# A change to a kernel

A Trainium2 kernel in Tile for eight cores. Each change is traced through the code before it is run; then its result is given, and at the end why.

## The inputs

From the reference program:

~~~python
kernel_name = 'mk_prb_d1_jaxref_r4_805a1b'
_drawn_inputs = setup_float32
def setup_float32(seed: int=0):
    np.random.seed(seed)
    _w = jnp.asarray
    def _L0_attn_setup():
        import jax, jax.numpy as jnp
        import numpy as np
        E, H, W = (256, 16, 64)
        D = E // H
        def _rmsnorm(t, w):
            eps = jnp.finfo(t.dtype).eps
            return t * jax.lax.rsqrt(jnp.mean(t * t, axis=-1, keepdims=True) + eps) * w
        key = jax.random.key(0)
        ks = jax.random.split(key, 11)
        B, T = (2, 512)
        s = 1.0 / np.sqrt(E)
        return {'x': jax.random.normal(ks[0], (B, T, E), jnp.float32), 'wq': jax.random.normal(ks[1], (E, E), jnp.float32) * s, 'bq': jnp.zeros((E,), jnp.float32), 'wk': jax.random.normal(ks[2], (E, E), jnp.float32) * s, 'bk': jnp.zeros((E,), jnp.float32), 'wv': jax.random.normal(ks[3], (E, E), jnp.float32) * s, 'bv': jnp.zeros((E,), jnp.float32), 'wo': jax.random.normal(ks[4], (E, E), jnp.float32) * s, 'bo': jnp.zeros((E,), jnp.float32), 'qn_w': jnp.ones((D,), jnp.float32), 'kn_w': jnp.ones((D,), jnp.float32)}
    _L0_attn_in = _L0_attn_setup()
    def _L0_ffn_setup():
        import jax, jax.numpy as jnp
        import numpy as np
        B, T, D, FF, E, TOP_K = (8, 512, 256, 1024, 8, 2)
        key = jax.random.key(0)
        kx, kr, k1, k2 = jax.random.split(key, 4)
        x = jax.random.normal(kx, (B, T, D), dtype=jnp.float32)
        Wr = jax.random.normal(kr, (E, D), dtype=jnp.float32) * 0.02
        W1 = jax.random.normal(k1, (E, D, FF), dtype=jnp.float32) * 0.02
        W2 = jax.random.normal(k2, (E, FF, D), dtype=jnp.float32) * 0.02
        return {'x': x, 'Wr': Wr, 'W1': W1, 'W2': W2}
    _L0_ffn_in = _L0_ffn_setup()
    _d = {'L0_attn_x': _L0_attn_in['x'], 'L0_attn_wq': _L0_attn_in['wq'], 'L0_attn_bq': _L0_attn_in['bq'], 'L0_attn_wk': _L0_attn_in['wk'], 'L0_attn_bk': _L0_attn_in['bk'], 'L0_attn_wv': _L0_attn_in['wv'], 'L0_attn_bv': _L0_attn_in['bv'], 'L0_attn_wo': _L0_attn_in['wo'], 'L0_attn_bo': _L0_attn_in['bo'], 'L0_attn_qn_w': _L0_attn_in['qn_w'], 'L0_attn_kn_w': _L0_attn_in['kn_w'], 'L0_ffn_Wr': _L0_ffn_in['Wr'], 'L0_ffn_W1': _L0_ffn_in['W1'], 'L0_ffn_W2': _L0_ffn_in['W2']}
    _x0 = _d['L0_attn_x']
    _d['L0_attn_x'] = jax.random.normal(jax.random.fold_in(jax.random.key(0), 1), (8, 1024, 256), dtype=_x0.dtype)
    del _x0
    return _d
def setup_float32(seed=0):
    import zlib
    import numpy as np
    out = dict(_drawn_inputs(seed))
    spreads = {'L0_attn_bq': (0.0, 0.479),
     'L0_attn_bk': (0.0, 0.8),
     'L0_attn_bv': (0.0, 0.1),
     'L0_attn_bo': (0.0, 0.1),
     'L0_attn_qn_w': (1.0, 0.6),
     'L0_attn_kn_w': (1.0, 0.2)}
    factors = {}
    for name, (base, spread) in spreads.items():
        noise = np.random.default_rng([zlib.crc32(name.encode()), seed]).standard_normal(out[name].shape)
        drawn = base * np.exp(spread * noise) if base else spread * noise
        out[name] = jnp.asarray(drawn.astype(out[name].dtype))
    for name, factor in factors.items():
        out[name] = (out[name] * factor).astype(out[name].dtype)
    return out
def setup_inputs():
    return {k: jnp.asarray(v).astype(jnp.bfloat16) for k, v in setup_float32(0).items()}
~~~

## The kernel

This version passes the check below. Lines that stand in the diff are not repeated here, as marked.

~~~python
import numpy as np
from contextlib import ExitStack
from concourse import mybir, bass
from concourse.libnrt import PhysicalAddress, get_dma_mask_from_physical, logical_to_physical_core_id
BF = mybir.dt.bfloat16
F32 = mybir.dt.float32
I32 = mybir.dt.int32
U32 = mybir.dt.uint32
ACT = mybir.ActivationFunctionType
OP = mybir.AluOpType
AX = mybir.AxisListType
NT = (5, 3)
T0 = (0, 5)
ROWS = (1280, 768)
CAP = (384, 256)
GRID = (512, 256)
SAFE = 60.0
def input_shard_spec():
    return {"L0_attn_x": (("core_a", "core_b", "hbm"), None, None)}
def _consts():
    import ml_dtypes
    p = np.arange(128)
    ident = np.eye(128)
    upper = (p[:, None] < p[None, :]).astype(float)
    ones = np.ones((128, 128))
    blkA = np.zeros((128, 32))
    blkA[p, p // 16] = 1.0
    blkT = np.zeros((128, 128))
    for j in range(4):
        for h in range(8):
# ... lines 31 to 38 stand in the diff
    par = np.stack([(p // 16) % 2 == 0, (p // 16) % 2 == 1], 1).astype(float)
    eps = np.tile(np.array([1e-5, np.finfo(np.float32).eps]), (128, 1))
    cf = np.concatenate([rev, j2048, scanm, par, eps], 1).astype(np.float32)
    cfb = np.ascontiguousarray(cf).view(ml_dtypes.bfloat16)
    rk = (np.arange(8)[None, :] < np.arange(8)[:, None]).astype(np.float32)
    rk = np.repeat(rk[:, None, :], 128, 1)
    return np.concatenate([cb[:, 0:128], cfb, cb[:, 128:]], 1), cf.shape[1], np.ascontiguousarray(rk)
def kernel(tc, ins, outs):
    nc = tc.nc
    V, A, P, T, SP = nc.vector, nc.scalar, nc.gpsimd, nc.tensor, nc.sync
    with ExitStack() as es:
        es.enter_context(tc.manual_schedule(engines={mybir.EngineType.PE, mybir.EngineType.Activation, mybir.EngineType.DVE, mybir.EngineType.SP}))
        _body(tc, ins, outs, es, nc, V, A, P, T, SP)
def _body(tc, ins, outs, es, nc, V, A, P, T, SP):
    x = ins["L0_attn_x"]
    out = outs[0]
    W1 = ins["L0_ffn_W1"]
    W2 = ins["L0_ffn_W2"]
    G = [list(range(8))]
    cbn, ncf, rkn = _consts()
    cbd = nc.inline_tensor(cbn, name="cbd")
    rkd = nc.inline_tensor(rkn, name="rkd")
    cp = es.enter_context(tc.sbuf_pool(name="c", bufs=1))
# ... lines 62 to 78 stand in the diff
    xs = cp.tile([128, 8, 256], BF, name="xs")
    xv = x[0].rearrange("(t p) d -> p t d", p=128)
    c1 = 128 + 2 * ncf
    SP.dma_start(out=xs[:, 0:4, :], in_=xv[:, 0:4, :])
    A.dma_start(out=cb[:, 0:c1], in_=cbd[:, 0:c1])
    SP.dma_start(out=xs[:, 4:8, :], in_=xv[:, 4:8, :])
    wr = cp.tile([8, 256], BF, name="wr")
    A.dma_start(out=wr[:], in_=ins["L0_ffn_Wr"][:, :])
    SP.dma_start(out=cb[:, c1:], in_=cbd[:, c1:])
    wq = cp.tile([128, 4, 2, 256], BF, name="wq")
    vec = cp.tile([6, 128], BF, name="vec")
    qk_n = cp.tile([1, 32], BF, name="qk_n")
    bo = cp.tile([1, 256], BF, name="bo")
    rk = cp.tile([128, 8], F32, name="rk")
    for i, nm in enumerate(("wq", "wk", "wv", "wo")):
        SP.dma_start(out=wq[:, i], in_=ins["L0_attn_" + nm].rearrange("(k p) f -> p k f", p=128))
    for i, nm in enumerate(("bq", "bk", "bv")):
        A.dma_start(out=vec[2 * i:2 * i + 2, :], in_=ins["L0_attn_" + nm].rearrange("(g p) -> g p", p=128))
    SP.dma_start(out=qk_n[:, 0:16], in_=ins["L0_attn_qn_w"].rearrange("(o f) -> o f", o=1))
    SP.dma_start(out=qk_n[:, 16:32], in_=ins["L0_attn_kn_w"].rearrange("(o f) -> o f", o=1))
    SP.dma_start(out=bo[:], in_=ins["L0_attn_bo"].rearrange("(o f) -> o f", o=1))
    pid = SP.partition_id()
    SP.dma_start(out=rk[:], in_=rkd[bass.ds(pid, 1), :, :].rearrange("o p r -> p (o r)"))
    w1 = cp.tile([128, 16384], BF, name="w1")
    w2 = cp.tile([128, 16384], BF, name="w2")
    def load_w1(e, eng):
        eng.dma_start(out=w1[:, e * 2048:(e + 1) * 2048].rearrange("p (k f) -> p k f", k=2), in_=W1[e].rearrange("(k p) f -> p k f", p=128))
    def load_w2(e, eng):
        eng.dma_start(out=w2[:, e * 2048:(e + 1) * 2048].rearrange("p (k f) -> p k f", k=8), in_=W2[e].rearrange("(k p) f -> p k f", p=128))
# ... lines 108 to 129 stand in the diff
    for t in range(8):
# ... lines 131 to 168 stand in the diff
    oh = [cp.tile(S3, F32, name=f"oh{k}") for k in range(2)]
    lv = cp.tile([128, 2, 8], F32, name="lv")
    rm = cp.tile([128, 8], F32, name="rm")
    M = cp.tile([128, 8, 8], BF, name="M")
    Mp = cp.tile([128, 8, 8], BF, name="Mp")
    Mt = cp.tile([128, 2, 8], BF, name="Mt")
    cnt = cp.tile([128, 2, 8], F32, name="cnt")
    loff = cp.tile([128, 2, 8], F32, name="loff")
    cum = cp.tile([128, 8, 8], F32, name="cum")
    lpos = cp.tile([128, 2, 8], F32, name="lpos")
    sidx = cp.tile([128, 2, 8], I32, name="sidx")
    tmp2 = cp.tile([128, 2, 8, 8], F32, name="tmp2")
    V.memset(Mp[:], 0.0)
    def routing():
        V.tensor_tensor(tmp[:], mv[:, :, 0:1].to_broadcast(S3), pl[:, 64:72].unsqueeze(1).to_broadcast(S3), OP.mult)
        yield
        V.tensor_tensor(L[:], pl[:, 0:64].rearrange("p (t e) -> p t e", e=8), tmp[:], OP.subtract)
        yield
        for k in range(2):
            V.tensor_reduce(lv[:, k, :], L[:], AX.X, OP.max)
            yield
            V.tensor_tensor(tmp[:], L[:], lv[:, k, :].unsqueeze(2).to_broadcast(S3), OP.is_equal)
            yield
            V.tensor_tensor(tmp[:], tmp[:], rev.unsqueeze(1).to_broadcast(S3), OP.mult)
            yield
            V.tensor_reduce(rm[:], tmp[:], AX.X, OP.max)
            yield
            V.tensor_tensor(oh[k][:], rev.unsqueeze(1).to_broadcast(S3), rm[:].unsqueeze(2).to_broadcast(S3), OP.is_equal)
            yield
            if k == 0:
                V.scalar_tensor_tensor(L[:], oh[0][:], -1e30, L[:], OP.mult, OP.add)
                yield
        V.tensor_tensor(M[:], oh[0][:], oh[1][:], OP.add)
        yield
        for j in range(5):
            for h in range(2):
                t = T0[h] + j
                if j < NT[h]:
                    dst = Mp[:, t + 1, :] if j + 1 < NT[h] else Mt[:, h, :]
                    V.tensor_tensor(dst, Mp[:, t, :], M[:, t, :], OP.add)
            yield
        T.matmul(pc[:, 64:80], lhsT=ones, rhs=Mt[:].rearrange("p h e -> p (h e)"), start=True, stop=True)
        T.matmul(pc[:, 0:64], lhsT=upper, rhs=M[:].rearrange("p t e -> p (t e)"), start=True, stop=False)
        T.matmul(pc[:, 0:64], lhsT=ones, rhs=Mp[:].rearrange("p t e -> p (t e)"), start=False, stop=True)
        V.tensor_copy(cnt[:].rearrange("p h e -> p (h e)"), pc[:, 64:80])
        yield
        V.tensor_tensor_scan(loff[:].rearrange("p h e -> p (h e)"), scanm, cnt[:].rearrange("p h e -> p (h e)"), 0.0, OP.mult, OP.add)
        yield
        V.tensor_tensor(loff[:], loff[:], cnt[:], OP.subtract)
        yield
        for h in range(2):
            a, n = T0[h], NT[h]
            V.tensor_tensor(cum[:, a:a + n, :], pc[:, 8 * a:8 * (a + n)].rearrange("p (t e) -> p t e", e=8),
                            loff[:, h, :].unsqueeze(1).to_broadcast([128, n, 8]), OP.add)
        yield
        for k in range(2):
            V.tensor_tensor(tmp2[:, k], oh[k][:], cum[:], OP.mult)
        yield
        V.tensor_reduce(lpos[:], tmp2[:], AX.X, OP.add)
# ... lines 228 to 261 stand in the diff
    one1 = cp.tile([1, 1], F32, name="one1")
    V.memset(one1[:], 1.0)
    blkw = cp.tile([128, 2], F32, name="blkw")
    bnd = cp.tile([1, 2], F32, name="bnd")
    wt = cp.tile([128, 2, 8], F32, name="wt")
# ... lines 267 to 282 stand in the diff
        lr = ap.tile([128, 512], F32, name="lr", bufs=1)
        rr = ap.tile([128, 512], BF, name="rr", bufs=2)
        A.activation(lr[:], ss[:], ACT.Ln, bias=epsl[:, 1:2], scale=1.0 / 16)
        A.activation(rr[:], lr[:], ACT.Exp, scale=-0.5)
        sss[c] = rr
    def qk_norm(c):
        rr = sss[c]
        for j in (2, 3, 0, 1):
            g = j % 2
            bc = mid()
            T.matmul(bc[:], lhsT=blkT[32 * j:32 * j + 32, :], rhs=rr[32 * j:32 * j + 32, :], start=True, stop=True)
            if j >= 2:
                V.tensor_tensor(kT[:, g, 64 + c * 512:64 + (c + 1) * 512], qb[c, j][:], bc[:], OP.mult)
                yield
            else:
# ... lines 298 to 338 stand in the diff
        V.reciprocal(ri[:], pov[:, :, 16])
        yield
        aos[t] = ap.tile([128, 16, 16], BF, name="ao")
# ... lines 342 to 351 stand in the diff
        V.tensor_tensor(wt[:, 1, :], wt[:, 1, :], rstd[:], OP.mult)
        yield
        A.activation(wt[:, 1, :], wt[:, 1, :], ACT.Exp)
        V.tensor_scalar(wt[:, 0, :], wt[:, 1, :], 1.0, None, OP.add)
        yield
        V.reciprocal(wt[:, 0, :], wt[:, 0, :])
        yield
# ... lines 359 to 369 stand in the diff
            for k in range(2):
                src = xn[:, t, :] if h == 0 else sg[:, t - 5, k, :]
                i = P.indirect_dma_start(out=xsd[h][:, :], out_offset=bass.IndirectOffsetOnAxis(ap=sidx[:, k, t:t + 1], axis=0), in_=src, in_offset=None)
                tc.declare_no_dep(i.ins, group=f"scat{h}", reason="the rows of two scatters are disjoint")
                tc.add_to_no_dep_group(f"scat{h}", i.ins)
    allc = cp.tile([128, 8, 16], F32, name="allc")
    cre = cp.tile([128, 8, 8], F32, name="cre")
    tot = cp.tile([128, 8], F32, name="tot")
    base = cp.tile([128, 2, 8], F32, name="base")
    eoff = cp.tile([128, 8], F32, name="eoff")
    BT = cp.tile([128, 2, 9, 8], F32, name="BT")
    B = cp.tile([128, 2, 9], F32, name="B")
    w = cp.tile([128, 2, 8], F32, name="w")
    wc = cp.tile([128, 2, 8], F32, name="wc")
    tab = cp.tile([128, 2, 2, 8], I32, name="tab")
    def chunks():
        V.tensor_tensor(cre[:], allc[:, :, 0:8], allc[:, :, 8:16], OP.add)
        yield
        V.tensor_reduce(tot[:], cre[:].rearrange("p r e -> p e r"), AX.X, OP.add)
        V.tensor_tensor(cre[:], cre[:], rk[:].unsqueeze(2).to_broadcast([128, 8, 8]), OP.mult)
        yield
        V.tensor_reduce(base[:, 0, :], cre[:].rearrange("p r e -> p e r"), AX.X, OP.add)
        V.tensor_tensor_scan(eoff[:], scanm[:, 0:8], tot[:], 0.0, OP.mult, OP.add)
        yield
        V.tensor_tensor(eoff[:], eoff[:], tot[:], OP.subtract)
        yield
        V.tensor_tensor(base[:, 0, :], base[:, 0, :], eoff[:], OP.add)
        yield
        V.tensor_tensor(base[:, 1, :], base[:, 0, :], cnt[:, 0, :], OP.add)
        yield
        S9 = [128, 9, 8]
        for h in range(2):
            V.tensor_tensor(BT[:, h], j2048.unsqueeze(2).to_broadcast(S9), base[:, h, :].unsqueeze(1).to_broadcast(S9), OP.subtract)
        yield
        for h in range(2):
            V.scalar_tensor_tensor(BT[:, h], BT[:, h], 0.0, cnt[:, h, :].unsqueeze(1).to_broadcast(S9), OP.max, OP.min)
        yield
        V.tensor_reduce(B[:], BT[:], AX.X, OP.add)
        yield
        V.tensor_tensor(w[:], B[:, :, 1:9], B[:, :, 0:8], OP.subtract)
        V.tensor_copy(tab[:, 0], B[:, :, 0:8])
        yield
        for h in range(2):
            V.tensor_scalar(wc[:, h], w[:, h], 1.0, float(CAP[h]), OP.max, OP.min)
        yield
        V.tensor_copy(tab[:, 1], wc[:])
    def run(*gens):
        gens = list(gens)
        while gens:
            for g_ in list(gens):
                try:
# ... lines 421 to 479 stand in the diff
    for h in range(2):
        V.memset(xgT[h][:, :, ROWS[h]:], 0.0)
        n = ROWS[h] // 128
        ld = SP.dma_start(out=xg[h][:], in_=xsd[h][:, :].rearrange("(t p) d -> p t d", p=128))
        for c in range(0, n, 4):
            m = min(4, n - c)
            ps = midb()
            for k in range(2):
                for t in range(m):
                    T.transpose(ps[:, k * 512 + t * 128:k * 512 + (t + 1) * 128], xg[h][:, c + t, k * 128:(k + 1) * 128], ident)
            V.tensor_copy(xgT[h][:, :, c * 128:(c + m) * 128], ps[:].rearrange("p (k f) -> p k f", k=2)[:, :, 0:m * 128])
    srT = [T.shape_register(i) for i in range(4)]
    srA = [A.shape_register(i) for i in range(4)]
    slots = [(h, e) for h in range(2) for e in range(8)]
    state = {}
    def slot_pre(i):
        h, e = slots[i]
        cap, grid = CAP[h], GRID[h]
        cs = V.value_load(tab[0:1, 0, h, e:e + 1], min_val=0, max_val=ROWS[h])
        wp = T.value_load(tab[0:1, 1, h, e:e + 1], min_val=1, max_val=cap)
        wa = A.value_load(tab[0:1, 1, h, e:e + 1], min_val=1, max_val=cap)
        sr, sa = srT[i % 4], srA[i % 4]
        T.move_shape([sr], [[(1, wp)]])
        A.move_shape([sa], [[(1, wa), (grid, 1024 // grid)]])
        xc = wk.tile([128, 2, cap], BF, name=f"xc{h}")
        V.tensor_copy(xc[:], xgT[h][:, :, bass.ds(cs, cap)])
        hs = wk.tile([128, 8 * grid], BF, name="hs", tag="hs", padded_shape=[128, 4096])
        state[i] = (hs, cs, sr, sa, xc)
    def slot_w1(i):
        h, e = slots[i]
        cap, grid = CAP[h], GRID[h]
        hs, cs, sr, sa, xc = state[i]
        nb = 1024 // grid
        for f0 in range(0, 8, nb):
            ph = bigs[(f0 // nb) % 2]
            for f in range(nb):
                for k in range(2):
                    o = e * 2048 + k * 1024 + (f0 + f) * 128
                    T.matmul(ph[:, f * grid:f * grid + cap].shape_from_register(sr), lhsT=w1[:, o:o + 128],
                             rhs=xc[:, k, :].shape_from_register(sr), start=(k == 0), stop=(k == 1))
            A.activation(hs[:, f0 * grid:(f0 + nb) * grid].shape_from_register(sa), ph[:].shape_from_register(sa), ACT.Gelu)
            yield
            if nb == 4:
                yield
    def slot_w2(i):
        h, e = slots[i]
        cap, grid = CAP[h], GRID[h]
        hs, cs, sr, sa, xc = state[i]
        for dk in range(2):
            if h == 0 or dk == 0:
                py = mid()
            o_ = 0 if h == 0 else dk * 256
            for f in range(8):
                o = e * 2048 + f * 256 + dk * 128
                T.matmul(py[:, o_:o_ + cap].shape_from_register(sr), lhsT=w2[:, o:o + 128], rhs=hs[:, f * grid:f * grid + cap].shape_from_register(sr), start=(f == 0), stop=(f == 7))
                if f == 3:
                    yield
            if h == 0:
                V.tensor_copy(yT[h][:, dk, bass.ds(cs, cap)], py[:, 0:cap])
            yield
        if h == 1:
            V.tensor_copy(yT[h][:, :, bass.ds(cs, cap)], py[:].rearrange("p (k f) -> p k f", k=2))
    def y_rows(h, c, m, ys):
        ps = midb()
        for t in range(m):
            for dk in range(2):
                T.transpose(ps[:, t * 256 + dk * 128:t * 256 + dk * 128 + 128], yT[h][:, dk, (c + t) * 128:(c + t + 1) * 128], ident)
        A.copy(ys.rearrange("p t d -> p (t d)"), ps[:, 0:m * 256])
    def part0_rows():
        for c in (0, 4, 8):
            m = min(4, 10 - c)
            ys = wk.tile([128, 4, 256], BF, name="ys")
            y_rows(0, c, m, ys[:, 0:m, :])
            SP.dma_start(out=ydr[c * 128:(c + m) * 128, :].rearrange("(t p) d -> p t d", p=128), in_=ys[:, 0:m, :])
    def rank_arm(i):
        for arm in tc.SwitchCoreId([mybir.EngineType.Pool]):
            r = arm.logical % 8
            p0 = logical_to_physical_core_id(arm.logical - r, arm.node_id_4, trn_type="TRN2")
            pa = PhysicalAddress.from_phys(p0, node_id=arm.node_id_4)
            mk = get_dma_mask_from_physical(arm.pa.phys, p0)
            if r == 0:
                n = 0
                for q in range(1, 8):
                    ph_ = logical_to_physical_core_id(arm.logical + q, arm.node_id_4, trn_type="TRN2")
                    n += bin(get_dma_mask_from_physical(ph_, p0)).count("1")
                cc.wait_inc(cc.sems[i], n, acquire=[recv[i][:]])
            else:
# ... lines 567 to 577 stand in the diff
            y = wk.tile([128, 256], BF, name=f"yg{k}", bufs=5)
            P.indirect_dma_start(out=y[:], out_offset=None, in_=ydr[:, :], in_offset=bass.IndirectOffsetOnAxis(ap=sidx[:, k, t:t + 1], axis=0))
# ... lines 580 to 589 stand in the diff
        if i < 15:
            slot_pre(i + 1)
        run(*([slot_w1(i)] if i < 16 else []), *([slot_w2(i - 1)] if i > 0 else []))
        if i == 8:
            part0_rows()
            ygs = [gather_tile(t) for t in range(5)]
        if i >= 11 and i < 16:
            combine_tile(i - 11, ygs[i - 11])
            rank_arm(i - 11)
            write_out(i - 11)
    ys1 = wk.tile([128, 6, 256], BF, name="ys1", bufs=1)
    y_rows(1, 0, 4, ys1[:, 0:4, :])
# ... lines 602 to 611 stand in the diff
~~~

## The check

Each version is built for the chip and then run in the instruction-level simulator with its race detector on. The run must end, and the outputs must be finite and agree with the reference within bounds. A version can fail by a data race, a semaphore race, a deadlock, NaN or inf, wrong values, a read of memory that it has not written, or a refusal by the build. The simulator fills memory that was never written with NaN and refuses most reads of bytes that still belong to an earlier tile. Tile gives a tile its slot at its first write; tiles of one tag take their slots in the order in which the code first writes them, while other ready work may be reordered; a deadlock over slots is found when the kernel is built. The race detector takes semaphore waits and drains, with what follows from them, as order. Queue order serves between TensorE's matmuls and transposes, except in the row-tile case below; on another engine it does not order a compute instruction's write after an earlier compute instruction's read, whatever the distance. It also counts as data races, when nothing orders them, two engines on one PSUM bank and 32-partition quadrant, reads included; two matmuls from different row tiles of one tiling mode into one bank and quadrant; and two Pool instructions in which different Q7 cores both read or both write the same 16 partitions, the cores being counted from each operand's start partition. A wait on an engine's compute instruction covers its earlier compute instructions. Most reads of SBUF or PSUM bytes last written under another tensor's name are refused, padding included.

## Change 1, to the kernel above

~~~diff
--- before.py
+++ after.py
@@ -31,8 +31,11 @@
             blkT[32 * j + h, 16 * h:16 * h + 16] = 1.0
     q = np.arange(64)
     mask = np.where(p[:, None] < 64, p[:, None] > q[None, :], (p[:, None] - 64) <= q[None, :])
-    madd = np.where(np.tile(mask, (1, 8)), 0.0, -30000.0)
-    cb = np.concatenate([ident, upper, ones, blkA, blkT, madd, np.tile(mask, (1, 16)).astype(float)], 1).astype(ml_dtypes.bfloat16)
+    inval = np.where(mask, 0.0, -30000.0)
+    lA = np.tile(inval[:, 0:32].T, (4, 1))
+    lB = np.tile(inval[:, 32:64].T, (4, 1))
+    rsel = np.tile(np.eye(32), (4, 8))
+    cb = np.concatenate([ident, upper, ones, blkA, blkT, lA, lB, rsel], 1).astype(ml_dtypes.bfloat16)
     rev = np.tile(8.0 - np.arange(8), (128, 1))
     j2048 = np.tile(2048.0 * np.arange(9), (128, 1))
     scanm = np.tile((np.arange(16) % 8 != 0).astype(float), (128, 1))
@@ -62,17 +65,15 @@
     at_es = ExitStack()
     ap = at_es.enter_context(tc.sbuf_pool(name="ap", bufs=2))
     dp = es.enter_context(tc.tile_pool(name="d", bufs=1, space=bass.MemoryType.DRAM))
-    pp = es.enter_context(tc.psum_pool(name="pp", bufs=1))
-    bigs = [pp.tile([128, 1024], F32, name=f"big{i}") for i in range(2)]
-    mids = [pp.tile([128, 512], F32, name=f"mid{i}") for i in range(4)]
+    pp = at_es.enter_context(tc.psum_pool(name="pp", bufs=1))
+    mids = [pp.tile([128, 512], F32, name=f"mid{i}") for i in range(8)]
     rot = [0]
+    rng = [0, 8]
     def mid():
         rot[0] += 1
-        return mids[rot[0] % 4]
+        return mids[rng[0] + rot[0] % (rng[1] - rng[0])]
     def midb():
         return mid()[:].bitcast(BF)
-    def bank(i):
-        return bigs[i // 2][:, (i % 2) * 512:(i % 2) * 512 + 512]
     A.preload_act_table_set("natural_log_exp_and_others")
     NCB = cbn.shape[1]
     cb = cp.tile([128, NCB], BF, name="cb")
@@ -108,22 +109,22 @@
     ident = cb[:, 0:128]
     cf = cb[:, 128:c1].bitcast(F32)
     rev, j2048, scanm, par, epsl = cf[:, 0:8], cf[:, 8:17], cf[:, 17:33], cf[:, 33:35], cf[:, 35:37]
-    upper, ones, blkA, blkT, madd, mmul = cb[:, c1:c1 + 128], cb[:, c1 + 128:c1 + 256], cb[:, c1 + 256:c1 + 288], cb[:, c1 + 288:c1 + 416], cb[:, c1 + 416:c1 + 928], cb[:, c1 + 928:c1 + 1952]
+    upper, ones, blkA, blkT, lAB, rsel = cb[:, c1:c1 + 128], cb[:, c1 + 128:c1 + 256], cb[:, c1 + 256:c1 + 288], cb[:, c1 + 288:c1 + 416], cb[:, c1 + 416:c1 + 672], cb[:, c1 + 672:c1 + 928]
     zt = cp.tile([128, 512], BF, name="zt")
     V.memset(zt[:].bitcast(U32), 0)
-    for i in range(4):
+    for i in range(8):
         T.matmul(mids[i][:], lhsT=zt[:, 0:128], rhs=zt[:], start=True, stop=True)
-        T.matmul(bank(i), lhsT=zt[:, 0:128], rhs=zt[:], start=True, stop=True)
     def warm(n):
+        zb = mid()
         for i in range(n):
-            T.matmul(bank(i % 4), lhsT=zt[:, 0:128], rhs=zt[:], start=True, stop=True)
-    xnT = ap.tile([128, 2, 1088], BF, name="xnT", bufs=1)
+            T.matmul(zb[:], lhsT=zt[:, 0:128], rhs=zt[:], start=True, stop=True)
+    xnT = ap.tile([128, 2, 1024], BF, name="xnT", bufs=1)
     kT = ap.tile([128, 2, 1088], BF, name="kT", bufs=1)
-    vx = ap.tile([128, 2, 8, 16, 17], BF, name="vx", bufs=1)
-    V.memset(xnT[:, :, 0:64], 0.0)
+    va = ap.tile([128, 8, 16, 17], BF, name="va", bufs=1)
+    vs = ap.tile([128, 8, 16, 17], BF, name="vs", bufs=1)
     V.memset(kT[:, :, 0:64], 0.0)
-    V.memset(vx[:, :, :, :, 16:17], 1.0)
-    V.memset(vx[0:64, 1, 0, :, 16:17], 0.0)
+    V.memset(va[:, :, :, 16:17], 1.0)
+    V.memset(vs[0:64, 0, :, :], 0.0)
     sg = ap.tile([128, 3, 2, 640], BF, name="sg", bufs=1)
     P.memset(sg[:].rearrange("p t k f -> p (t k f)").bitcast(U32), 0)
     recv = [cp.tile([128, 8, 256], BF, name=f"recv{t}") for t in range(8)]
@@ -131,38 +132,51 @@
         P.memset(recv[t][:].rearrange("p r f -> p (r f)").bitcast(U32), 0)
     st = cp.tile([128, 8, 6], F32, name="st")
     mv = cp.tile([128, 8, 2], F32, name="mv")
-    xT = ap.tile([128, 2, 1024], BF, name="xT", tag="xT", bufs=1)
+    xT = ap.tile([128, 2, 1024], BF, name="xT", tag="pe", bufs=2)
     wrT = cp.tile([128, 2, 8], BF, name="wrT")
-    ps = midb()
-    for k in range(2):
-        T.transpose(ps[:, k * 8:k * 8 + 8], wr[:, k * 128:(k + 1) * 128], ident[0:8, 0:8])
-    pst = []
-    for c in range(2):
-        pst.append(midb())
-        for k in range(2):
-            for t in range(4):
-                T.transpose(pst[c][:, k * 512 + t * 128:k * 512 + (t + 1) * 128], xs[:, 4 * c + t, k * 128:(k + 1) * 128], ident)
-        A.copy(xT[:, :, c * 512:(c + 1) * 512], pst[c][:, :].rearrange("p (k f) -> p k f", k=2))
-    V.bn_stats(out=st[:, 0, :], in_=xs[:, 0, :])
-    V.tensor_copy(wrT[:].rearrange("p k e -> p (k e)"), ps[:, 0:16])
-    for t in range(1, 8):
-        V.bn_stats(out=st[:, t, :], in_=xs[:, t, :])
-        V.bn_aggr(out=mv[:, t - 1, :], in_=st[:, t - 1, :])
-    V.bn_aggr(out=mv[:, 7, :], in_=st[:, 7, :])
     rstd = cp.tile([128, 8], F32, name="rstd")
-    nmr = cp.tile([128, 8], F32, name="nmr")
-    A.activation(rstd[:], mv[:, :, 1], ACT.Ln, bias=epsl[:, 0:1])
-    A.activation(rstd[:], rstd[:], ACT.Exp, scale=-0.5)
     xn = ap.tile([128, 5, 256], BF, name="xn", bufs=1)
     def xrow(t):
         return xn[:, t, :] if t < 5 else sg[:, t - 5, 0, 0:256]
+    def transposes(c, row):
+        ps = midb()
+        for k in range(2):
+            for t in range(4):
+                T.transpose(ps[:, k * 512 + t * 128:k * 512 + (t + 1) * 128], row(4 * c + t)[:, k * 128:(k + 1) * 128], ident)
+        return ps[:, :].rearrange("p (k f) -> p k f", k=2)
+    def stats_pair(t):
+        V.bn_stats(out=st[:, t, :], in_=xs[:, t, :])
+        V.bn_stats(out=st[:, t + 1, :], in_=xs[:, t + 1, :])
+        V.bn_aggr(out=mv[:, t, :], in_=st[:, t, :])
+        V.bn_aggr(out=mv[:, t + 1, :], in_=st[:, t + 1, :])
+    def root(c):
+        A.activation(rstd[:, 4 * c:4 * c + 4], mv[:, 4 * c:4 * c + 4, 1], ACT.Ln, bias=epsl[:, 0:1])
+        A.activation(rstd[:, 4 * c:4 * c + 4], rstd[:, 4 * c:4 * c + 4], ACT.Exp, scale=-0.5)
+    def normed(t):
+        V.tensor_scalar(xrow(t), xs[:, t, :], mv[:, t, 0:1], rstd[:, t:t + 1], OP.subtract, OP.mult)
+    pw = midb()
+    for k in range(2):
+        T.transpose(pw[:, k * 8:k * 8 + 8], wr[:, k * 128:(k + 1) * 128], ident[0:8, 0:8])
+    pst = [transposes(c, lambda t: xs[:, t, :]) for c in range(2)]
+    stats_pair(0)
+    stats_pair(2)
+    root(0)
+    A.copy(xT[:, :, 0:512], pst[0])
+    A.copy(xT[:, :, 512:1024], pst[1])
+    V.tensor_copy(wrT[:].rearrange("p k e -> p (k e)"), pw[:, 0:16])
+    stats_pair(4)
+    for t in range(4):
+        normed(t)
+    pn = transposes(0, xrow)
+    stats_pair(6)
+    root(1)
+    V.tensor_copy(xnT[:, :, 0:512], pn)
     pl = mid()
     for t in range(8):
         for k in range(2):
             T.matmul(pl[:, t * 8:t * 8 + 8], lhsT=xT[:, k, t * 128:(t + 1) * 128], rhs=wrT[:, k, :], start=(k == 0), stop=(k == 1))
     for k in range(2):
         T.matmul(pl[:, 64:72], lhsT=ones, rhs=wrT[:, k, :], start=(k == 0), stop=(k == 1))
-    warm(8)
     S3 = [128, 8, 8]
     L = cp.tile(S3, F32, name="L")
     tmp = cp.tile(S3, F32, name="tmp")
@@ -228,34 +242,22 @@
         yield
         V.tensor_copy(sidx[:], lpos[:])
     def side_work():
-        V.scalar_tensor_tensor(nmr[:], mv[:, :, 0], -1.0, rstd[:], OP.mult, OP.mult)
-        yield
-        for t in (0, 2, 4, 6):
-            V.tensor_scalar(xrow(t), xs[:, t, :], mv[:, t, 0:1], rstd[:, t:t + 1], OP.subtract, OP.mult)
-            A.activation(xrow(t + 1), xs[:, t + 1, :], ACT.Identity, bias=nmr[:, t + 1:t + 2], scale=rstd[:, t + 1:t + 2])
-            yield
+        for t in range(4, 8):
+            normed(t)
+            yield
+        pn = transposes(1, xrow)
         V.scalar_tensor_tensor(prod[:], qk_n[:, 0:16].unsqueeze(1).to_broadcast([1, 8, 16]), 0.25, qk_n[:, 16:32].unsqueeze(1).to_broadcast([1, 8, 16]), OP.mult, OP.mult)
         yield
+        V.tensor_copy(xnT[:, :, 512:1024], pn)
+        yield
+        ps = mid()
+        T.matmul(ps[:, 0:1], lhsT=prod[:].rearrange("o a b -> o (a b)"), rhs=one1[:], start=True, stop=True)
         V.tensor_reduce(bnd[:, 0:1], prod[:].rearrange("o a b -> o (a b)"), AX.X, OP.max, apply_absolute_value=True)
         yield
+        V.tensor_scalar(blkw[:], par, ps[:, 0:1], None, OP.mult)
+        yield
         V.tensor_scalar(bnd[:, 1:2], bnd[:, 0:1], SAFE / 16.0, None, OP.is_le)
         yield
-        for c in range(2):
-            ps = midb()
-            for k in range(2):
-                for t in range(4):
-                    T.transpose(ps[:, k * 512 + t * 128:k * 512 + (t + 1) * 128], xrow(4 * c + t)[:, k * 128:(k + 1) * 128], ident)
-            A.copy(xnT[:, :, 64 + c * 512:64 + (c + 1) * 512], ps[:, :].rearrange("p (k f) -> p k f", k=2))
-            if c == 0:
-                ps = midb()
-                T.transpose(ps[:, 0:6], vec[:], ident[0:6, 0:6])
-                V.tensor_copy(vb[:], ps[:, 0:4])
-                V.tensor_copy(bvT[:], ps[:, 4:6])
-                yield
-                ps = mid()
-                T.matmul(ps[:, 0:1], lhsT=prod[:].rearrange("o a b -> o (a b)"), rhs=one1[:], start=True, stop=True)
-                V.tensor_scalar(blkw[:], par, ps[:, 0:1], None, OP.mult)
-                yield
     vb = cp.tile([128, 4], F32, name="vb")
     bvT = cp.tile([128, 2], BF, name="bvT")
     prod = cp.tile([1, 8, 16], F32, name="prod")
@@ -267,16 +269,17 @@
     qx = ap.tile([128, 2, 2, 1024], BF, name="qx", bufs=1)
     qb = {}
     sss = {}
-    def qk_mm(c):
-        for j in range(4):
+    def qk_mm(c, hi=4, lo=0):
+        for j in range(lo, hi):
+            ps = mid()
             for k in range(2):
-                T.matmul(bank(j), lhsT=wq[:, j // 2, k, (j % 2) * 128:(j % 2) * 128 + 128], rhs=xnT[:, k, 64 + c * 512:64 + (c + 1) * 512], start=(k == 0), stop=(k == 1))
+                T.matmul(ps[:], lhsT=wq[:, j // 2, k, (j % 2) * 128:(j % 2) * 128 + 128], rhs=xnT[:, k, c * 512:(c + 1) * 512], start=(k == 0), stop=(k == 1))
             qb[c, j] = ap.tile([128, 512], BF, name="qb", bufs=8)
-            A.activation(qb[c, j][:], bank(j), ACT.Identity, bias=vb[:, j:j + 1])
+            A.activation(qb[c, j][:], ps[:], ACT.Identity, bias=vb[:, j:j + 1])
     def qk_sq(c):
         ss = mid()
         for j in range(4):
-            sq = ap.tile([128, 512], BF, name="sq", bufs=3)
+            sq = ap.tile([128, 512], BF, name="sq", bufs=2)
             V.tensor_tensor(sq[:], qb[c, j][:], qb[c, j][:], OP.mult)
             T.matmul(ss[32 * j:32 * j + 32, :], lhsT=blkA, rhs=sq[:], start=True, stop=True)
             yield
@@ -298,41 +301,45 @@
                 for e in range(2):
                     V.scalar_tensor_tensor(qx[:, g, e, c * 512:(c + 1) * 512], bc[:], blkw[:, e:e + 1], qb[c, j][:], OP.mult, OP.mult)
                     yield
-    def v_proj(t2, s):
+    def v_proj(t2):
         ps = mid()
         for u in range(2):
-            c0 = (2 * t2 + u) * 128 + (0 if s else 64)
+            c0 = (2 * t2 + u) * 128
             for k in range(2):
                 T.matmul(ps[:, u * 256:(u + 1) * 256], lhsT=xnT[:, k, c0:c0 + 128], rhs=wq[:, 2, k, :], start=(k == 0), stop=(k == 1))
-        A.copy(vx[:, s, 2 * t2:2 * t2 + 2, :, 0:16].rearrange("p t h d -> p (t h) d"), ps[:].rearrange("p (th d) -> p th d", d=16))
+        A.copy(va[:, 2 * t2:2 * t2 + 2, :, 0:16].rearrange("p t h d -> p (t h) d"), ps[:].rearrange("p (th d) -> p th d", d=16))
+    def v_shift(c):
+        lo = max(4 * c, 1)
+        SP.dma_start(out=vs[64:128, 4 * c:4 * c + 4, :, :], in_=va[0:64, 4 * c:4 * c + 4, :, :])
+        SP.dma_start(out=vs[0:64, lo:4 * c + 4, :, :], in_=va[64:128, lo - 1:4 * c + 3, :, :])
     at = cp.tile([128, 2, 1024], BF, name="at")
     pes, pos, aos = {}, {}, {}
     def scores(t, half):
         rs = (2 * half, 2 * half + 1)
-        if half == 0:
-            for r in rs:
-                T.matmul(bank(r), lhsT=ident, rhs=madd, start=True, stop=False)
         for u in range(2):
             b = 2 * t + u
             for g in range(2):
                 for r in rs:
-                    T.matmul(bank(r)[:, u * 256 + g * 128:u * 256 + g * 128 + 128], lhsT=kT[32 * r:32 * r + 32, g, 64 * b:64 * b + 128],
-                             rhs=qx[32 * r:32 * r + 32, g, :, 64 * b:64 * b + 64], start=(half == 1), stop=(half == 1 or (u == 1 and g == 1)))
+                    T.matmul(mids[r][:, u * 256 + g * 128:u * 256 + g * 128 + 128], lhsT=kT[32 * r:32 * r + 32, g, 64 * b:64 * b + 128],
+                             rhs=qx[32 * r:32 * r + 32, g, :, 64 * b:64 * b + 64], start=(u == 0 and g == 0), stop=False)
+        for m in range(2):
+            for r in rs:
+                T.matmul(mids[r][:].rearrange("p (c q) -> p c q", q=64)[:, :, m * 32:m * 32 + 32], lhsT=lAB[32 * r:32 * r + 32, m * 128:m * 128 + 128],
+                         rhs=rsel[32 * r:32 * r + 32, :], start=False, stop=(m == 1))
         if half == 0:
-            pes[t] = ap.tile([128, 2048], BF, name="pe", bufs=2)
-        A.activation(pes[t][:, half * 1024:(half + 1) * 1024], bigs[half][:], ACT.Exp)
-        if half == 1:
-            V.tensor_tensor(pes[t][:, 1024:2048], pes[t][:, 1024:2048], mmul, OP.mult)
+            pes[t] = ap.tile([128, 2048], BF, name="pe", tag="pe", bufs=2)
+        for r in rs:
+            A.activation(pes[t][:, r * 512:(r + 1) * 512], mids[r][:], ACT.Exp)
     def av(t, half):
         if half == 0:
             pos[t] = mid()
+        pv = pes[t][:].rearrange("p (r u g e q) -> p r u g e q", r=4, u=2, g=2, e=2)
         for r in (2 * half, 2 * half + 1):
             for g in range(2):
                 for e in range(2):
                     hd = g * 8 + 2 * r + e
                     for u in range(2):
-                        c0 = r * 512 + u * 256 + g * 128 + e * 64
-                        T.matmul(pos[t][u * 64:u * 64 + 64, hd * 17:hd * 17 + 17], lhsT=pes[t][:, c0:c0 + 64], rhs=vx[:, 1 - u, t, hd, :], start=True, stop=True)
+                        T.matmul(pos[t][u * 64:u * 64 + 64, hd * 17:hd * 17 + 17], lhsT=pv[:, r, u, g, e, :], rhs=(va if u else vs)[:, t, hd, :], start=True, stop=True)
     def at_norm(t):
         pov = pos[t][:, 0:272].rearrange("p (h d) -> p h d", d=17)
         ri = ap.tile([128, 16], F32, name="ri")
@@ -342,10 +349,17 @@
         V.tensor_tensor(aos[t][:], pov[:, :, 0:16], ri[:].unsqueeze(2).to_broadcast([128, 16, 16]), OP.mult)
         yield
     def at_tr(t):
-        ps = midb()
+        ps = mid()[:].bitcast(BF)
         for k in range(2):
             T.transpose(ps[:, k * 128:(k + 1) * 128], aos[t][:].rearrange("p h d -> p (h d)")[:, k * 128:(k + 1) * 128], ident)
         V.tensor_copy(at[:, :, t * 128:(t + 1) * 128], ps[:, 0:256].rearrange("p (k f) -> p k f", k=2))
+    xres = cp.tile([128, 8, 256], F32, name="xres")
+    def wo_tile(t):
+        ps = mid()
+        for k in range(2):
+            T.matmul(ps[:, 0:256], lhsT=at[:, k, t * 128:(t + 1) * 128], rhs=wq[:, 3, k, :], start=(k == 0), stop=False)
+        T.matmul(ps[:, 0:256], lhsT=ones[0:1, :], rhs=bo2[:], start=False, stop=True)
+        V.tensor_tensor(xres[:, t, :], ps[:, 0:256], xs[:, t, :], OP.add)
     def gates():
         V.tensor_tensor(wt[:, 1, :], lv[:, 1, :], lv[:, 0, :], OP.subtract)
         yield
@@ -359,11 +373,9 @@
         V.tensor_tensor(wt[:, 1, :], wt[:, 1, :], wt[:, 0, :], OP.mult)
         yield
         for t in range(3):
-            V.tensor_copy(sg[:, t, 1, 0:256], sg[:, t, 0, 0:256])
-            yield
+            P.tensor_copy(sg[:, t, 1, 0:256], sg[:, t, 0, 0:256])
             for k in range(2):
-                V.tensor_scalar(sg[:, t, k, 256 + 128 * t:384 + 128 * t], ident, wt[:, k, 5 + t:6 + t], None, OP.mult)
-            yield
+                P.tensor_scalar(sg[:, t, k, 256 + 128 * t:384 + 128 * t], ident, wt[:, k, 5 + t:6 + t], None, OP.mult)
     xsd = [dp.tile([1280, 256], BF, name="xsd0"), dp.tile([768, 640], BF, name="xsd1")]
     def scatter(h):
         for t in range(T0[h], T0[h] + NT[h]):
@@ -421,59 +433,85 @@
                     next(g_)
                 except StopIteration:
                     gens.remove(g_)
+    pvv = midb()
+    T.transpose(pvv[:, 0:6], vec[:], ident[0:6, 0:6])
+    V.tensor_copy(vb[:], pvv[:, 0:4])
+    V.tensor_copy(bvT[:], pvv[:, 4:6])
+    qk_mm(0)
+    rg, sd = routing(), side_work()
+    for _ in range(13):
+        next(rg)
+        next(sd, None)
+    for _ in sd:
+        pass
+    v_proj(0)
+    v_proj(1)
+    qk_mm(1, 2)
     pc = mid()
-    run(routing(), side_work())
+    run(rg, qk_sq(0))
     cc = es.enter_context(tc.collective(replica_groups=G, shared_outs=[r[:] for r in recv] + [allc[:]], sems=9))
     inc = cc.remote_dma_broadcast_einops(allc[:], cnt[:].rearrange("p h e -> p (h e)"), remote_sem=cc.sems[8], repeat="R p f -> S p R f")
     scatter(0)
     cc.wait_inc(cc.sems[8], inc, acquire=[allc[:]])
     load_w1(0, SP)
     load_w2(0, SP)
-    qk_mm(0)
-    for t2 in range(2):
-        for s_ in range(2):
-            v_proj(t2, s_)
-    run(qk_sq(0), gates())
+    v_shift(0)
+    qk_mm(1, 4, 2)
+    load_w1(1, A)
+    run(gates(), qk_norm(0))
     scatter(1)
-    load_w1(1, A)
-    qk_mm(1)
     load_w2(1, A)
-    run(qk_norm(0), qk_sq(1))
-    for t2 in range(2, 4):
-        for s_ in range(2):
-            v_proj(t2, s_)
-    load_w1(2, A)
-    run(qk_norm(1))
-    load_w2(2, A)
+    bo2 = cp.tile([1, 256], BF, name="bo2")
     ps = mid()
     for k in range(2):
         T.matmul(ps[0:1, 0:256], lhsT=bvT[:, k:k + 1], rhs=wq[:, 3, k, :], start=(k == 0), stop=(k == 1))
-    bo2 = cp.tile([1, 256], BF, name="bo2")
     V.tensor_tensor(bo2[:], ps[0:1, 0:256], bo[:], OP.add)
-    ch = chunks()
-    wl = [(f, e) for e in range(3, 8) for f in (load_w1, load_w2)]
-    for t in range(10):
+    rng[0] = 4
+    v_proj(2)
+    v_proj(3)
+    v_shift(1)
+    def second():
+        for _ in qk_sq(1):
+            yield
+        yield
+        for _ in qk_norm(1):
+            yield
+        for _ in chunks():
+            yield
+    se = second()
+    wl = [(f, e) for e in range(2, 8) for f in (load_w1, load_w2)]
+    for t in range(11):
         if t < 8:
             scores(t, 0)
         if 1 <= t <= 8:
             av(t - 1, 0)
+        for _ in range(2):
+            if wl and t < 7:
+                f_, e_ = wl.pop(0)
+                f_(e_, A)
         if t < 8:
             scores(t, 1)
-            for _ in range(2):
-                if wl and t < 6:
-                    f_, e_ = wl.pop(0)
-                    f_(e_, A)
-        if t >= 2:
-            at_tr(t - 2)
         if 1 <= t <= 8:
             av(t - 1, 1)
             for _ in at_norm(t - 1):
-                next(ch, None)
-    for _ in ch:
+                next(se, None)
+        for _ in range(5 if t < 3 else 2):
+            next(se, None)
+        if 2 <= t <= 9:
+            at_tr(t - 2)
+        if t >= 3:
+            wo_tile(t - 3)
+    for _ in se:
         pass
     ydr = dp.tile([ROWS[0], 256], BF, name="ydr")
     at_es.close()
     wk = es.enter_context(tc.sbuf_pool(name="wk", bufs=2, reuse_waits="tile"))
+    pq = es.enter_context(tc.psum_pool(name="pq", bufs=1, reuse_waits="tile"))
+    bigs = [pq.tile([128, 1024], F32, name=f"big{i}") for i in range(2)]
+    mids = [pq.tile([128, 512], F32, name=f"md{i}") for i in range(4)]
+    rng[:] = [0, 4]
+    for z in mids:
+        T.matmul(z[:], lhsT=zt[:, 0:128], rhs=zt[:], start=True, stop=True)
     xgT = [cp.tile([128, 2, ROWS[h] + CAP[h]], BF, name=f"xgT{h}") for h in range(2)]
     yT = [wk.tile([128, 2, ROWS[h] + CAP[h]], BF, name=f"yT{h}", bufs=1) for h in range(2)]
     xg = [cp.tile([128, 10, 256], BF, name="xg0"), cp.tile([128, 6, 640], BF, name="xg1")]
@@ -567,11 +605,6 @@
                 cc.remote_dma(recv[i][:, r, :], recv[i][:, 0, :], remote_sem=cc.sems[i], pid=pa.pnc, routing_id=pa.rid, dma_engine_mask=mk)
     def write_out(t):
         SP.dma_start(out=out[:, t * 128:(t + 1) * 128, :].rearrange("r p d -> p r d"), in_=recv[t][:])
-    def resid(t, ps, first_stop):
-        T.matmul(ps, lhsT=ident, rhs=xs[:, t, :], start=True, stop=False)
-        for k in range(2):
-            T.matmul(ps, lhsT=at[:, k, t * 128:(t + 1) * 128], rhs=wq[:, 3, k, :], start=False, stop=False)
-        T.matmul(ps, lhsT=ones[0:1, :], rhs=bo2[:], start=False, stop=first_stop)
     def gather_tile(t):
         yg = []
         for k in range(2):
@@ -580,10 +613,8 @@
             yg.append(y)
         return yg
     def combine_tile(t, yg):
-        ps = mid()
-        resid(t, ps[:, 0:256], True)
         acc = wk.tile([128, 256], F32, name="acc")
-        V.scalar_tensor_tensor(acc[:], yg[0][:], wt[:, 0, t:t + 1], ps[:, 0:256], OP.mult, OP.add)
+        V.scalar_tensor_tensor(acc[:], yg[0][:], wt[:, 0, t:t + 1], xres[:, t, :], OP.mult, OP.add)
         V.scalar_tensor_tensor(recv[t][:, 0, :], yg[1][:], wt[:, 1, t:t + 1], acc[:], OP.mult, OP.add)
     slot_pre(0)
     for i in range(17):
@@ -602,10 +633,9 @@
     y_rows(1, 4, 2, ys1[:, 4:6, :])
     for t in range(3):
         ps = mid()
-        resid(5 + t, ps[:, 0:256], False)
         for c in range(6):
-            T.matmul(ps[:, 0:256], lhsT=xg[1][:, c, 256 + 128 * t:384 + 128 * t], rhs=ys1[:, c, :], start=False, stop=(c == 5))
-        A.copy(recv[5 + t][:, 0, :], ps[:, 0:256])
+            T.matmul(ps[:, 0:256], lhsT=xg[1][:, c, 256 + 128 * t:384 + 128 * t], rhs=ys1[:, c, :], start=(c == 0), stop=(c == 5))
+        V.tensor_tensor(recv[5 + t][:, 0, :], ps[:, 0:256], xres[:, 5 + t, :], OP.add)
     for t in range(3):
         rank_arm(5 + t)
         write_out(5 + t)
~~~

### Trace

1. Hunks in order.
   - Constants: `madd`/mask become `lA`, `lB` (128 columns each) and `rsel` (256).
   - Pools: `pp` moves to `at_es`, eight one-bank `mids`; `mid()` rotates over `rng`.
   - Start-up: `warm` uses a mid and its call goes; `xnT` narrows; `vx` becomes `va`, `vs`.
   - Statistics: split in halves; `xT` shares tag `pe`; `nmr` goes.
   - `side_work`, `qk_mm`, `sq` (bufs 2), `v_proj`, new `v_shift`.
   - `scores`, `av`: mask by matmul. New `xres`, `wo_tile`. `gates`: copies move to Pool.
   - Main sequence reordered; pool `pq` (two `big`, four `md`) opens after `at_es.close()`.
   - `combine_tile` and the tail add `xres` instead of calling `resid`.

2. Mask arithmetic. `lA` row i, column p holds inval[p, i]; `rsel` row i has a 1 at columns 32c+i, c = 0..7. The product at (p, c, i) is inval[p, i]. The output view `"p (c q) -> p c q"`, q=64, sliced at m*32, has 8*32 = 256 columns, equal to `rsel`. m=0 takes queries 0..31, m=1 takes 32..63 through `lAB[.., 128:256]`. A 3-D side against a 2-D side already occurs in the score matmul (`qx[.., g, :, ..]` is [32,2,64]). The mask is right.

3. Do the flags keep the sums? For r=0, the (u0,g0) matmul has start=True, which by the Trainium skill's PSUM page clears the written bits of the whole 2 KiB bank. The next three, at columns 128, 256 and 384, find clear bits and overwrite. Both mask matmuls then find all 512 columns set and add. Masked scores are near -29952, so Exp gives 0; `mmul` is no longer needed.

4. Do row tiles meet in one bank? `mids[r]` receives only row tile r in `scores`. One of the earlier writers from another row tile is in `qk_norm(0)`: it takes calls 21 to 24, banks 5, 6, 7, 0, so bank 0 holds row tile j=1. Its V reads precede `scores(0,0)` in the code and wait on that matmul; the new write waits on those reads. The order is by semaphore, not merely by queue.

5. Rotation count. `pw` 1, `pst` 2 and 3, `pn` 4, `pl` 5, `pvv` 6, `qk_mm(0)` 7..10, side work 11 and 12, `v_proj` 13 (bank 5, that of `pl`) and 14, `qk_mm(1,2)` 15 and 16, `pc` 17, `ss` 18, `qk_mm(1,4,2)` 19 and 20. `pl` is read by routing's first two steps, before call 13. `pc` (bank 1) is next taken by call 25, for `bo2`, after routing ended. No live bank is retaken.

6. Does the generator split leave routing in the right place? Yields before `M`: 2, then 6 for k=0, then 5 for k=1, giving 13. `pc` is therefore assigned before the generator reaches its matmuls. Side work has 4+1+1+1+1+1 = 9 yields and is drained, so `blkw` and both halves of `xnT` exist before `qk_mm(1,2)`.

7. Loop with `rng[0]=4`. t=0: both halves of scores, then five `next(se)`: four `qk_sq(1)` steps and the Ln/Exp; `ss` (call 28, bank 4) is finished. t=1: `pos[0]` is call 29, bank 5; `at_norm(0)` reads it on its two steps, interleaved with calls 30 and 31; call 33 takes bank 5 again only after those reads in code order. All six yields of `qk_norm(1)` fit in the seven steps of t=1. Scores t=3 read kT columns up to 576, the end of half 0; t=4 needs half 1, present since t=1. Last trip t=10: `wo_tile(7)`, whose `at_tr(7)` ran at t=9.

8. Values. `vs[64:128,t]` is `va[0:64,t]` and `vs[0:64,t]` is `va[64:128,t-1]`; `v_shift(1)` has lo=4 and its second DMA reads va tiles 3..6, tile 3 from `v_proj(1)`. `vs[0:64,0]` is memset to zero, ones column included. Even blocks (u=0) cover positions 128t-64 onwards, hence `vs`; odd ones use `va`. Every byte read is written, and the DMAs are tracked tile accesses.

9. Slots. Tag `pe`: `xT` first, `pes[0]` second, `pes[1]` reuses `xT`'s slot after the `pl` matmuls; both are 4096 bytes. `pes[t]` waits for `av(t-2,1)`, issued in trip t-1. `qb` has exactly eight tiles; `aos[t]` waits for `at_tr(t-2)` at trip t. No wait points forward.

10. SBUF, in bytes. `cp`: w1, w2 and recv 98304; cb (1130 columns) 2260; xs, wq and at 12288; xres 8192; xgT 10752; xg 12800; the remainder 8080; sum 152676. `ap`: xnT 4096, kT 4352, va+vs 8704, sg 7680, pe 8192, xn 2560, qx 8192, qb 8192, sq, lr and rr 6144, ri and ao 1152; sum 59264. Together 211940, against about 208 KiB, even if the late xg tiles counted alongside `ap`. Padding to 32 bytes adds under 200. It fits. PSUM is exactly 8 banks before and 8 after.

11. Is a new PSUM tile read before it is written? `py[:, 0:cap]` is read beyond the wp columns written, but every `md` is zeroed over 512 columns by `for z in mids`. The `big` tiles are not zeroed: `A.activation` reads `shape_from_register(sa)`, that is wa columns per grid block, and the matmuls write wp columns there; both load `tab[0:1, 1, h, e:e+1]`. Read and write extents match. The first writes reuse banks under `reuse_waits="tile"`.

12. Pool operands: `sg`, `ident` and `wt` all lie in SBUF, starting at partition 0 over 128 partitions, so each Q7 core keeps its own partitions. The scatter reads `sg` afterwards through tracked dependencies. `xres` adds have one PSUM input; `combine_tile` has none.

13. Loads: `wl` has 12 entries, popped two per trip at t = 0..5; experts 0 and 1 are loaded earlier. The Wo product, `bo2` and x enter `xres` once, and `resid` is gone from both consumers, so nothing is added twice.

14. Weighing: no fault was followed to a failure. The riskiest new access is the unzeroed `big` read, closed by the equal wp and wa; next is the bank reuse across pools. The forecast is a pass, with some residue for builder rules on the second PSUM pool and on Pool's `tensor_scalar`.

Verdict before the run: it passes the check (chance of passing: 80 in 100).

### Result

The version passed the check.

## Why change 1 passed

A near version was refused by the build:

~~~text
AssertionError: matmul: the stationary operand (lhsT) lowers to [[2048, 128], [256, 2], [1, 32]], which must be a [K, M] pattern with exactly one free dimension (got 3 dims including the partition dim); slice or rearrange lhsT so its free dims merge (the compiler back end: "RHS AP can only have one free dimension")
~~~

From that version to this one (the hunks that bear on the fault; 2 others are left out):

~~~diff
--- before.py
+++ after.py
@@ -317,18 +317,16 @@
     def scores(t, half):
         rs = (2 * half, 2 * half + 1)
-        for m in range(2):
-            for r in rs:
-                T.matmul(mids[r][:, m * 256:m * 256 + 256], lhsT=lAB[32 * r:32 * r + 32, m * 128:m * 128 + 128], rhs=rsel[32 * r:32 * r + 32, :],
-                         start=True, stop=False, skip_group_check=True)
         for u in range(2):
             b = 2 * t + u
             for g in range(2):
                 for r in rs:
-                    T.matmul(mids[r][:].rearrange("p (qh u g e q) -> p qh u g e q", qh=2, u=2, g=2, e=2)[:, :, u, g, :, :],
-                             lhsT=kT[32 * r:32 * r + 32, g, 64 * b:64 * b + 128],
-                             rhs=qx[32 * r:32 * r + 32, g, :, 64 * b:64 * b + 64].rearrange("p e (qh q) -> p qh e q", qh=2),
-                             start=False, stop=(u == 1 and g == 1), skip_group_check=True)
+                    T.matmul(mids[r][:, u * 256 + g * 128:u * 256 + g * 128 + 128], lhsT=kT[32 * r:32 * r + 32, g, 64 * b:64 * b + 128],
+                             rhs=qx[32 * r:32 * r + 32, g, :, 64 * b:64 * b + 64], start=(u == 0 and g == 0), stop=False)
+        for m in range(2):
+            for r in rs:
+                T.matmul(mids[r][:].rearrange("p (c q) -> p c q", q=64)[:, :, m * 32:m * 32 + 32], lhsT=lAB[32 * r:32 * r + 32, m * 128:m * 128 + 128],
+                         rhs=rsel[32 * r:32 * r + 32, :], start=False, stop=(m == 1))
         if half == 0:
-            pes[t] = ap.tile([128, 2048], BF, name="pe", bufs=2)
+            pes[t] = ap.tile([128, 2048], BF, name="pe", tag="pe", bufs=2)
         for r in rs:
             A.activation(pes[t][:, r * 512:(r + 1) * 512], mids[r][:], ACT.Exp)
@@ -336,5 +334,5 @@
         if half == 0:
             pos[t] = mid()
-        pv = pes[t][:].rearrange("p (r qh u g e q) -> p r qh u g e q", r=4, qh=2, u=2, g=2, e=2)
+        pv = pes[t][:].rearrange("p (r u g e q) -> p r u g e q", r=4, u=2, g=2, e=2)
         for r in (2 * half, 2 * half + 1):
             for g in range(2):
@@ -342,5 +340,5 @@
                     hd = g * 8 + 2 * r + e
                     for u in range(2):
-                        T.matmul(pos[t][u * 64:u * 64 + 64, hd * 17:hd * 17 + 17], lhsT=pv[:, r, :, u, g, e, :], rhs=(va if u else vs)[:, t, hd, :], start=True, stop=True)
+                        T.matmul(pos[t][u * 64:u * 64 + 64, hd * 17:hd * 17 + 17], lhsT=pv[:, r, u, g, e, :], rhs=(va if u else vs)[:, t, hd, :], start=True, stop=True)
     def at_norm(t):
         pov = pos[t][:, 0:272].rearrange("p (h d) -> p h d", d=17)
~~~

The riskiest place is the layout of the score bank, because `av` takes the probabilities as its stationary operand. The message states the rule: `lhsT` must be a [K, M] pattern with exactly one free dimension. The pages supplied do not state it.

The near version's `pv[:, r, :, u, g, e, :]` split the 64 queries into `qh` outermost and 32 inner columns. That lowers to the [256, 2], [1, 32] of the message, which cannot merge. Here `"p (r u g e q) -> p r u g e q"` keeps q whole, so `pv[:, r, u, g, e, :]` is 64 contiguous columns. The split into halves of 32 moves to the mask matmul's output, `"p (c q) -> p c q", q=64` sliced at `m * 32`. The build accepts that multi-dimensional output.

Reordering also protects the sums. The near version wrote the mask first with `start=True` for both m. By the PSUM page, the second start clears the bits of the whole 2 KiB bank on the quadrants written, so later scores would likely have overwritten the mask in columns 0 to 255 (not run; the refusal came first). Now only `start=(u == 0 and g == 0)` starts, and every mask matmul has `start=False` and adds to columns already written.

On a chip. No chip run of this version is shown, and a pass in the simulator leaves that open.

The trace in hindsight. The forecast was right. Step 3 decided the values: one start per bank, then three score blocks at 128, 256 and 384, then the mask added. Step 2 compared operand ranks for the mask matmul, but no step counted the free dimensions of `lhsT=pv[:, r, u, g, e, :]`, the point on which the near version fell. The recount agrees: 13 and 9 yields, calls 28 to 33, 1130 constant columns, 211940 bytes including the 8080 remainder. Step 7's six yields and step 5's call count rest partly on lines that are printed only in the diff. The pass settles step 14's doubts about the second PSUM pool and Pool's `tensor_scalar` for the build and simulator only.

To carry over. When a change relays out a PSUM tile whose copy later serves as a matmul's `lhsT`, lower that slice to steps and counts and check that one free dimension remains; also check that no `start=True` into the bank comes between a write and a later matmul that must add to it.
